# A change to a kernel

A Trainium2 kernel in raw Bass. Each change is traced through the code before it is run; then its result is given, and at the end why.

## The inputs

From the reference program:

~~~python
kernel_name = 'mk_dlrm_tower_d1_rec_r8_0ac960'
~~~

The reference program's inputs, by name, type and shape:

~~~text
dense_ctx: float32 [512, 16]
ids: int32 [512, 39]
tbl_0: float32 [125000, 16]
tbl_1: float32 [1250, 16]
tbl_2: float32 [12500, 16]
tbl_3: float32 [1000, 16]
tbl_4: float32 [1250, 16]
tbl_5: float32 [1250, 16]
tbl_6: float32 [1000, 16]
tbl_7: float32 [1000, 16]
tbl_8: float32 [12500, 16]
tbl_9: float32 [1000, 16]
tbl_10: float32 [12500, 16]
tbl_11: float32 [12500, 16]
tbl_12: float32 [125000, 16]
tbl_13: float32 [12500, 16]
tbl_14: float32 [1250, 16]
tbl_15: float32 [125000, 16]
tbl_16: float32 [12500, 16]
tbl_17: float32 [1000, 16]
tbl_18: float32 [12500, 16]
tbl_19: float32 [125000, 16]
tbl_20: float32 [1000, 16]
tbl_21: float32 [12500, 16]
tbl_22: float32 [12500, 16]
tbl_23: float32 [1250, 16]
tbl_24: float32 [125000, 16]
tbl_25: float32 [12500, 16]
tbl_26: float32 [1000, 16]
tbl_27: float32 [1000, 16]
tbl_28: float32 [12500, 16]
tbl_29: float32 [1250, 16]
tbl_30: float32 [1250, 16]
tbl_31: float32 [125000, 16]
tbl_32: float32 [1000, 16]
tbl_33: float32 [125000, 16]
tbl_34: float32 [12500, 16]
tbl_35: float32 [125000, 16]
tbl_36: float32 [1250, 16]
tbl_37: float32 [1000, 16]
tbl_38: float32 [125000, 16]
W_top1: float32 [272, 512]
b_top1: float32 [512]
W_top2: float32 [512, 256]
b_top2: float32 [256]
W_top3: float32 [256, 1]
L0_rec_w0: float32 [39, 39, 128]
L0_rec_w1: float32 [39, 64, 128]
L0_rec_w2: float32 [39, 64, 128]
L0_rec_b0: float32 [128]
L0_rec_b1: float32 [128]
L0_rec_b2: float32 [128]
~~~

## The kernel

This version passes the check below. Parts that the changes do not touch are left out, as marked.

~~~python
import concourse.bass as bass
from concourse import mybir
from contextlib import ExitStack
BATCH, FIELDS, DIM = 512, 39, 16
PART = 128
OUT = 128
KEEP = OUT // 2
SUB = 32
N = DIM * SUB
CHUNKS = BATCH // SUB
BY = PART // SUB
GATHERS = -(-FIELDS // BY)
ROT = FIELDS // 2 + 1
ROT_PER_TILE = PART // FIELDS
T0 = -(-ROT // ROT_PER_TILE)
TURN = FIELDS + 1
ROWS0 = ROT_PER_TILE * TURN
LAST0 = (ROT - (T0 - 1) * ROT_PER_TILE) * TURN
T1 = -(-FIELDS // 2)
SKEW = 11
LAST = T1 - 1
TIMES = 5
LINES = TIMES * FIELDS
GT = 2
G0 = -(-T0 // GT)
G1 = T1 // GT
SPLIT = {0: (1,), 1: (2, 4, 6, 8), 2: (2, 5, 8)}
GROUPS = {0: G0, 1: G1, 2: G1}
WHOLE_SLOTS = 4
RAW_SLOTS = 2
PART_SLOTS = 4
LAG = 2
SECTION = 4
SECTIONS = T1 // SECTION
STORES = 2 * BY
FOLDS = 3
H1, H2, DENSE = 512, 256, 16
def tiles_of(layer, g):
    return range(GT * g, min(T0 if layer == 0 else T1 - 1, GT * g + GT))
def whole_tiles(layer):
    return [t for g in range(GROUPS[layer]) if g not in SPLIT[layer] for t in tiles_of(layer, g)]
def split_tiles(layer):
    return [t for g in SPLIT[layer] for t in tiles_of(layer, g)]
def tower(nc, A, fields, out):
    fp32, fp32r, i32 = mybir.dt.float32, mybir.dt.float32r, mybir.dt.int32
    ALU, ACT = mybir.AluOpType, mybir.ActivationFunctionType
    RELU = ACT.Relu
    with ExitStack() as ctx:
        def sb(name, shape, dt=fp32):
            return ctx.enter_context(nc.sbuf_tensor(name, shape, dt))
        def bank(name):
            return ctx.enter_context(nc.psum_tensor(name, [PART, N], fp32))
        def sem(name):
            return ctx.enter_context(nc.semaphore(name))
        W = {n: len(whole_tiles(n)) for n in range(3)}
        P0, P1, P2 = (len(split_tiles(n)) for n in range(3))
        PARTS = P0 + P1 + P2 + 2
        w = [sb(f"w{n}", [PART, W[n], OUT]) for n in range(3)]
        w_high = sb("w_high", [PART, PARTS, OUT], fp32r)
        w_low = sb("w_low", [PART, PARTS, OUT], fp32r)
        wt3 = sb("wt3", [PART, H2 // PART])
        bias = sb("bias", [PART, 3])
        bt1 = sb("bt1", [PART, H1 // PART])
# ... lines 64 to 68 left out
        emb = [sb(f"emb{n}", [PART, GATHERS * DIM]) for n in range(2)]
        xt = sb("xt", [PART, 2, PART])
        rot = sb("rot", [PART, T0, N])
        rep = sb("rep", [ROWS0, N])
        bc = [sb(f"bc{n}", [PART, T1, N]) for n in range(2)]
        whole = sb("whole", [PART, WHOLE_SLOTS, GT, N])
        raw = sb("raw", [PART, RAW_SLOTS, GT, N])
        high = sb("high", [PART, PART_SLOTS, GT, N], fp32r)
        low = sb("low", [PART, PART_SLOTS, GT, N], fp32r)
        stack_raw = sb("stack_raw", [PART, N])
        stack = sb("stack", [PART, N], fp32r)
# ... lines 80 to 83 left out
        denseT = sb("denseT", [DENSE, BATCH])
        rows = bc[1][:, :, :].rearrange("p a n -> p (a n)").rearrange("p (t s) -> p t s", s=OUT)
        to_split = rows[:, 0:PARTS, :]
        w0_rev = rows[:, PARTS:PARTS + T0, :]
        wt1 = bc[0][:, 0:2, :]
        wt1_dense = bc[0][0:DENSE, 2, :]
        wt2 = bc[0][:, 3:5, :].rearrange("p a (b n) -> p (a b) n", n=H2)
# ... lines 91 to 94 left out
        xk = [bank(f"xk{n}") for n in range(2)]
        tp = bank("tp")
        top = [bank(f"top{n}") for n in range(2)]
        left0 = top[1][0:ROWS0, :]
        h1_banks = (top[0], top[1], tp, z[0])
        ids_in = sem("ids_in")
        w0_in = sem("w0_in")
# ... lines 102 to 108 left out
        w0_ready = sem("w0_ready")
        w_high_ready = sem("w_high_ready")
        w_low_ready = sem("w_low_ready")
        rows_ready = sem("rows_ready")
        gathered = [sem(f"gathered{n}") for n in range(2)]
        transposed = sem("transposed")
        xt_ready = sem("xt_ready")
        stored = sem("stored")
        rep_in = sem("rep_in")
        left_ready = sem("left_ready")
        rot_first = sem("rot_first")
        rot_rest = sem("rot_rest")
        bc_in = [[sem(f"bc_in{b}_{n}") for n in range(SECTIONS)] for b in range(2)]
        whole_ready = sem("whole_ready")
        whole_free = sem("whole_free")
        raw_ready = sem("raw_ready")
        high_ready = sem("high_ready")
        low_ready = sem("low_ready")
        parts_free = sem("parts_free")
        stack_ready = sem("stack_ready")
        stack_high = sem("stack_high")
        stack_low = sem("stack_low")
        stack_free = sem("stack_free")
# ... lines 132 to 143 left out
        written = sem("written")
        block = ctx.enter_context(nc.Block())
        CHUNK_ROWS = LINES * N
        ROWS = (ROWS0, PART, PART)
        PHASES = range(1, CHUNKS)
        IN = range(CHUNKS)
        STEPS = [(0, 0), (1, 0), (0, 1), (2, 0), (0, 2), (1, 1)]
        STEPS += [(layer, p + 2 - layer) for p in PHASES for layer in range(3) if p + 2 - layer in IN]
        EACH = [(layer, c, g) for layer, c in STEPS for g in range(GROUPS[layer])]
        WHOLE_NO = {x: n for n, x in enumerate(x for x in EACH if x[2] not in SPLIT[x[0]])}
        SPLIT_NO = {x: n for n, x in enumerate(x for x in EACH if x[2] in SPLIT[x[0]])}
        STACK_NO = {x: n for n, x in enumerate(x for x in STEPS if x[0])}
        FOLDED = [(0, 0), (1, 0), (0, 1), (0, 2), (1, 1)]
        FOLDED += [x for p in range(1, CHUNKS + 1) for x in ((2, p - 1), (0, p + 2), (1, p + 1)) if x[1] in IN]
        FOLD_NO = {x: n for n, x in enumerate(FOLDED)}
        PART_AT = {(layer, t): n for n, (layer, t) in enumerate((m, t) for m in range(3) for t in split_tiles(m))}
        WHOLE_AT = {(m, t): n for m in range(3) for n, t in enumerate(whole_tiles(m))}
        def wholes_to(layer, c, g):
            return max(WHOLE_NO[layer, c, h] for h in range(g + 1) if h not in SPLIT[layer]) + 1
        def splits_to(layer, c, g):
            return max(SPLIT_NO[layer, c, h] for h in range(g + 1) if h in SPLIT[layer]) + 1
        def layer0_read(engine, c):
            engine.wait_ge(whole_ready, wholes_to(0, c, G0 - 1))
            engine.wait_ge(raw_ready, splits_to(0, c, G0 - 1))
        def store_rows(queue, c, part):
            at, turns, again = c * CHUNK_ROWS, GATHERS * N, FIELDS * N
            first, width = (0, PART) if part == 0 else (PART // DIM, (GATHERS - PART // DIM) * DIM)
            for f in range(BY):
                if part and f == BY - 1:
                    width = (FIELDS - f * GATHERS - first) * DIM
                queue.dma_start(bass.AP(fields.tensor, at + f * turns + first * N, [[SUB, width], [again, TIMES], [1, SUB]]),
                                xt[0:width, part, None, f * SUB:(f + 1) * SUB].to_broadcast([width, TIMES, SUB])).then_inc(stored, 16)
        @block.sync
        def _(sp):
            sp.dma_start(ids_all[:, :, :], A["ids"]).then_inc(ids_in, 16)
            sp.dma_start(w[0][0:ROWS0, :, :], A["w0_whole"].rearrange("(t p) s -> p t s", p=ROWS0)).then_inc(w0_in, 16)
            sp.dma_start(to_split[0:ROWS0, 0:P0, :], A["w0_split"].rearrange("(t p) s -> p t s", p=ROWS0)).then_inc(w0_in, 16)
            sp.dma_start(w0_rev[0:ROWS0, :, :], A["w0_rev"].rearrange("(t p) s -> p t s", p=ROWS0)).then_inc(w0_in, 16)
            sp.dma_start(to_split[:, P0:PARTS, :], A["w12_split"].rearrange("(t p) s -> p t s", p=PART)).then_inc(split_in, 16)
            for layer in (1, 2):
                sp.dma_start(w[layer][:, :, :], A[f"w{layer}_whole"].rearrange("(t p) s -> p t s", p=PART)).then_inc(w12_in, 16)
# ... lines 185 to 190 left out
            def load_rotations(c):
                at = c * CHUNK_ROWS
                if c > 1:
                    sp.wait_ge(left_ready, c - 1)
                elif c:
                    layer0_read(sp, 0)
                for r in range(ROT_PER_TILE):
                    src = bass.AP(fields.tensor, at, [[N, TURN], [1, N]])
                    sp.dma_start(rep[r * TURN:(r + 1) * TURN, :], src).then_inc(rep_in, 16)
                if c > 1:
                    layer0_read(sp, c - 1)
                for first, last, arrived in ((0, GT, rot_first), (GT, T0, rot_rest)):
                    src = bass.AP(fields.tensor, at + first * ROT_PER_TILE * N, [[N, PART], [ROT_PER_TILE * N, last - first], [1, N]])
                    sp.dma_start(rot[:, first:last, :], src).then_inc(arrived, 16)
            def load_broadcasts(c, sections=range(SECTIONS)):
                at, b = c * CHUNK_ROWS, c % 2
                if c == 1:
                    sp.wait_ge(w0_ready, 2)
                    sp.wait_ge(w_high_ready, 2)
                    sp.wait_ge(w_low_ready, 2)
                for n in sections:
                    first, end = SECTION * n, min(LAST, SECTION * (n + 1))
                    if c >= 2:
                        g = (end - 1) // GT
                        sp.wait_ge(whole_ready, wholes_to(2, c - 2, g))
                        if g >= SPLIT[2][0]:
                            sp.wait_ge(raw_ready, splits_to(2, c - 2, g))
                    src = bass.AP(fields.tensor, at + (SKEW * first % FIELDS) * N, [[N, PART], [SKEW * N, end - first], [1, N]])
                    sp.dma_start(bc[b][:, first:end, :], src).then_inc(bc_in[b][n], 16)
                if SECTIONS - 1 not in sections:
                    return
                if c >= 2:
                    sp.wait_ge(stack_ready, STACK_NO[2, c - 2] + 1)
                for half in range(2):
                    src = bass.AP(fields.tensor, at + (SKEW * LAST % FIELDS) * N, [[N, KEEP], [1, N]])
                    sp.dma_start(bc[b][half * KEEP:(half + 1) * KEEP, LAST, :], src).then_inc(bc_in[b][SECTIONS - 1], 16)
# ... lines 227 to 250 left out
        def _(pool):
# ... lines 252 to 258 left out
            def gather(c):
                if c >= 2:
                    pool.wait_ge(transposed, c - 1)
                for j in range(GATHERS):
                    pool.indirect_dma_start(emb[c % 2][:, j * DIM:(j + 1) * DIM], None, A["tables"],
                                            bass.IndirectOffsetOnAxis(rows_all[:, c, j:j + 1], 0)).then_inc(gathered[c % 2], 16)
            def landed(c):
                pool.wait_ge(gathered[c % 2], (c // 2 + 1) * 16 * GATHERS)
            issued = {"folds": 0, "stacks": 0}
            def own_done():
                if issued["folds"]:
                    pool.wait_ge(folded, FOLDS * issued["folds"])
                if issued["stacks"]:
                    pool.wait_ge(stack_low, issued["stacks"])
            def stack_part(layer, c):
                own_done()
                pool.wait_ge(stack_high, STACK_NO[layer, c] + 1)
                pool.tensor_tensor(stack[KEEP:PART, :], stack_raw[KEEP:PART, :], stack[KEEP:PART, :], ALU.subtract).then_inc(stack_low, 1)
                issued["stacks"] += 1
            def fold(layer, c):
                n = FOLDS * FOLD_NO[layer, c]
                part = (slice(0, KEEP), slice(KEEP, PART), slice(0, PART))[layer]
                column = layer // 2
                src, width = direct[column], N // 2
                own_done()
                pool.wait_ge(d_ready[layer], c + 1)
                pool.tensor_tensor(halves[0][part, :], src[part, 0:width], src[part, width:2 * width], ALU.add).then_inc(d_free[layer], 1)
                pool.wait_ge(d_free[layer], c + 1)
                pool.tensor_tensor(halves[1][part, :], halves[0][part, 0:width // 2], halves[0][part, width // 2:width], ALU.add).then_inc(folded, 1)
                pool.wait_ge(folded, n + 1)
                pool.tensor_tensor(halves[2][part, :], halves[1][part, 0:width // 4], halves[1][part, width // 4:width // 2], ALU.add).then_inc(folded, 1)
                pool.wait_ge(folded, n + 2)
                pool.tensor_tensor(logits[part, column, c * SUB:(c + 1) * SUB], halves[2][part, 0:SUB], halves[2][part, SUB:2 * SUB], ALU.add).then_inc(folded, 1)
                issued["folds"] += 1
# ... lines 293 to 310 left out
            for p in range(1, CHUNKS + 1):
                if p + 4 in IN:
                    own_done()
                    gather(p + 4)
                    landed(p + 4)
                fold(2, p - 1)
                if p + 1 in IN:
                    stack_part(1, p + 1)
                if p + 2 in IN:
                    fold(0, p + 2)
# ... lines 321 to 325 left out
        def _(act):
# ... lines 327 to 334 left out
            def turned(c):
                act.wait_ge(transposed, c + 1)
                if c:
                    act.wait_ge(stored, c * 16 * STORES)
                rest = GATHERS * DIM - PART
                act.activation(xt[:, 0, :], tp[:, 0:PART], ACT.Copy).then_inc(xt_ready, 1)
                act.activation(xt[0:rest, 1, :], tp[0:rest, PART:2 * PART], ACT.Copy).then_inc(xt_ready, 1)
            def left_factor(c):
                act.wait_ge(rep_in, (c + 1) * 16 * ROT_PER_TILE)
                layer0_read(act, c - 1)
                act.activation(left0, rep[:, :], ACT.Copy).then_inc(left_ready, 1)
            def high_part(layer, c, g):
                k, m = SPLIT_NO[layer, c, g], ROWS[layer]
                act.wait_ge(raw_ready, k + 1)
                if k >= PART_SLOTS:
                    act.wait_ge(parts_free, k + 1 - PART_SLOTS)
                act.activation(high[0:m, k % PART_SLOTS], raw[0:m, k % RAW_SLOTS], ACT.Copy).then_inc(high_ready, 1)
            def stack_part(layer, c):
                n = STACK_NO[layer, c]
                act.wait_ge(stack_ready, n + 1)
                if n:
                    act.wait_ge(stack_free, n)
                act.activation(stack[:, :], stack_raw[:, :], ACT.Copy).then_inc(stack_high, 1)
            def kept(layer):
                for half in range(2):
                    act.activation(xk[layer][half * KEEP:(half + 1) * KEEP, :], z[layer][0:KEEP, :], RELU, bias=bias[0:KEEP, layer:layer + 1]).then_inc(x_ready[layer], 1)
            def layer0_out(c):
                act.wait_ge(whole_free, wholes_to(0, c, G0 - 1))
                if c:
                    act.wait_ge(d_free[0], c)
                act.activation(direct[0][0:KEEP, :], z[0][KEEP:OUT, :], RELU, bias=bias[KEEP:OUT, 0:1]).then_inc(d_ready[0], 1)
                if c:
                    act.wait_ge(stack_ready, STACK_NO[1, c - 1] + 1)
                kept(0)
            def layer1_direct(c):
                act.wait_ge(stack_free, STACK_NO[1, c] + 1)
                if c:
                    act.wait_ge(d_free[1], c)
                act.activation(direct[0][KEEP:OUT, :], z[1][KEEP:OUT, :], RELU, bias=bias[KEEP:OUT, 1:2]).then_inc(d_ready[1], 1)
            def layer1_kept(c):
                if c:
                    act.wait_ge(stack_ready, STACK_NO[2, c - 1] + 1)
                kept(1)
            def layer2_out(c):
                act.wait_ge(stack_free, STACK_NO[2, c] + 1)
                if c:
                    act.wait_ge(d_free[2], c)
                act.activation(direct[1][:, :], z[2][:, :], RELU, bias=bias[:, 2:3]).then_inc(d_ready[2], 1)
            act.wait_ge(small_in, 64)
            act.wait_ge(dense_t, 1)
            act.activation(denseT[:, :], top[0][0:DENSE, :], ACT.Copy).then_inc(dense_ready, 1)
            act.wait_ge(w0_ready, 2)
            act.activation(w_high[0:ROWS0, 0:P0, :], to_split[0:ROWS0, 0:P0, :], ACT.Copy).then_inc(w_high_ready, 1)
            act.wait_ge(split_in, 16)
            act.activation(w_high[:, P0:PARTS, :], to_split[:, P0:PARTS, :], ACT.Copy).then_inc(w_high_ready, 1)
            turned(0)
            act.wait_ge(xt_ready, 2)
            store_rows(act, 0, 1)
            turned(1)
            for g in SPLIT[0]:
                high_part(0, 0, g)
            layer0_out(0)
            for g in SPLIT[1]:
                high_part(1, 0, g)
            stack_part(1, 0)
# ... lines 400 to 402 left out
            turned(2)
            for g in SPLIT[0]:
                high_part(0, 1, g)
            layer0_out(1)
            for g in SPLIT[2]:
                high_part(2, 0, g)
            stack_part(2, 0)
            left_factor(2)
            for g in SPLIT[0]:
                high_part(0, 2, g)
            high_part(1, 1, SPLIT[1][0])
            turned(3)
            for g in SPLIT[1][1:]:
                high_part(1, 1, g)
# ... lines 417 to 421 left out
            for p in range(1, CHUNKS + 1):
                if p + 2 in IN:
                    for g in SPLIT[0]:
                        high_part(0, p + 2, g)
                layer2_out(p - 1)
                if p + 1 in IN:
                    high_part(1, p + 1, SPLIT[1][0])
                if p + 3 in IN:
                    turned(p + 3)
# ... lines 431 to 458 left out
            act.activation(y, xk[0][0:1, :], ACT.Copy).then_inc(y_ready, 1)
        @block.vector
        def _(dve):
            dve.wait_ge(w0_in, 48)
            nc.vector.tensor_tensor(w[0][0:ROWS0, :, :], w[0][0:ROWS0, :, :], w0_rev[0:ROWS0, 0:W[0], :], ALU.add).then_inc(w0_ready, 1)
            nc.vector.tensor_tensor(to_split[0:ROWS0, 0:P0, :], to_split[0:ROWS0, 0:P0, :], w0_rev[0:ROWS0, W[0]:T0, :], ALU.add).then_inc(w0_ready, 1)
            dve.wait_ge(w_high_ready, 1)
            dve.wait_ge(w0_ready, 2)
            nc.vector.tensor_tensor(w_low[0:ROWS0, 0:P0, :], to_split[0:ROWS0, 0:P0, :], w_high[0:ROWS0, 0:P0, :], ALU.subtract).then_inc(w_low_ready, 1)
            dve.wait_ge(split_in, 16)
            dve.wait_ge(w_high_ready, 2)
            nc.vector.tensor_tensor(w_low[:, P0:PARTS, :], to_split[:, P0:PARTS, :], w_high[:, P0:PARTS, :], ALU.subtract).then_inc(w_low_ready, 1)
            pending = []
            def low_part(layer, c, g):
                k, m = SPLIT_NO[layer, c, g], ROWS[layer]
                dve.wait_ge(high_ready, k + 1)
                nc.vector.tensor_tensor(low[0:m, k % PART_SLOTS], raw[0:m, k % RAW_SLOTS], high[0:m, k % PART_SLOTS], ALU.subtract).then_inc(low_ready, 1)
            def lows(age):
                for x in pending:
                    x[0] += 1
                while pending and pending[0][0] >= age:
                    low_part(*pending.pop(0)[1])
            def product(layer, c, g, left, right):
                m = ROWS[layer]
                if g in SPLIT[layer]:
                    k = SPLIT_NO[layer, c, g]
                    if k >= RAW_SLOTS:
                        dve.wait_ge(low_ready, k + 1 - RAW_SLOTS)
                    nc.vector.tensor_tensor(raw[0:m, k % RAW_SLOTS], left, right, ALU.mult).then_inc(raw_ready, 1)
                    pending.append([-1, (layer, c, g)])
                else:
                    n = WHOLE_NO[layer, c, g]
                    if n >= WHOLE_SLOTS:
                        dve.wait_ge(whole_free, n + 1 - WHOLE_SLOTS)
                    tiles = tiles_of(layer, g)
                    rows = LAST0 if layer == 0 and T0 - 1 in tiles else m
                    nc.vector.tensor_tensor(whole[0:rows, n % WHOLE_SLOTS, 0:len(tiles)], left, right, ALU.mult).then_inc(whole_ready, 1)
            def layer0(c):
                if c:
                    dve.wait_ge(left_ready, c)
                else:
                    dve.wait_ge(rep_in, 16 * ROT_PER_TILE)
                left = left0 if c else rep
                dve.wait_ge(rot_first, (c + 1) * 16)
                for g in range(G0):
                    if g == 1:
                        dve.wait_ge(rot_rest, (c + 1) * 16)
                    tiles = tiles_of(0, g)
                    m = LAST0 if T0 - 1 in tiles else ROWS0
                    product(0, c, g, rot[0:m, tiles[0]:tiles[-1] + 1, :], left[0:m, None, :].to_broadcast([m, len(tiles), N]))
                    lows(LAG)
            def fields_layer(layer, c):
                b, x = c % 2, xk[layer - 1]
                dve.wait_ge(x_ready[layer - 1], 2 * (c + 1))
                for g in range(G1):
                    if layer == 1 and g % (SECTION // GT) == 0:
                        n = g // (SECTION // GT)
                        dve.wait_ge(bc_in[b][n], (c // 2 + 1) * (16 if n < SECTIONS - 1 else 48))
                    tiles = tiles_of(layer, g)
                    product(layer, c, g, bc[b][:, tiles[0]:tiles[-1] + 1, :], x[:, None, :].to_broadcast([PART, len(tiles), N]))
                    lows(LAG)
                n = STACK_NO[layer, c]
                if n:
                    dve.wait_ge(stack_low, n)
                nc.vector.tensor_tensor(stack_raw[:, :], bc[b][:, LAST, :], x[:, :], ALU.mult).then_inc(stack_ready, 1)
                lows(LAG)
# ... lines 525 to 531 left out
        def _(pe):
            def transposes(c):
                pe.wait_ge(gathered[c % 2], (c // 2 + 1) * 16 * GATHERS)
                if c:
                    pe.wait_ge(xt_ready, 2 * c)
                nc.tensor.transpose(tp[:, 0:PART], emb[c % 2][:, 0:PART], ident[:, :])
                rest = GATHERS * DIM - PART
                nc.tensor.transpose(tp[0:rest, PART:2 * PART], emb[c % 2][:, PART:PART + rest], ident[:, :]).then_inc(transposed, 1)
            def split_group(layer, c, g):
                k, m = SPLIT_NO[layer, c, g], ROWS[layer]
                pe.wait_ge(low_ready, k + 1)
                for u, t in enumerate(tiles_of(layer, g)):
                    n, out_z = PART_AT[layer, t], z[layer][:, :]
                    nc.tensor.matmul(out_z, w_high[0:m, n, :], high[0:m, k % PART_SLOTS, u], start=False, stop=False)
                    nc.tensor.matmul(out_z, w_low[0:m, n, :], high[0:m, k % PART_SLOTS, u], start=False, stop=False)
                    ins = nc.tensor.matmul(out_z, w_high[0:m, n, :], low[0:m, k % PART_SLOTS, u], start=False, stop=False)
                ins.then_inc(parts_free, 1)
            def whole_group(layer, c, g):
                k = WHOLE_NO[layer, c, g]
                pe.wait_ge(whole_ready, k + 1)
                for u, t in enumerate(tiles_of(layer, g)):
                    m = LAST0 if layer == 0 and t == T0 - 1 else ROWS[layer]
                    ins = nc.tensor.matmul(z[layer][:, :], w[layer][0:m, WHOLE_AT[layer, t], :], whole[0:m, k % WHOLE_SLOTS, u],
                                           start=(t == 0), stop=(layer == 0 and t == T0 - 1))
                ins.then_inc(whole_free, 1)
            def stacked(layer, c):
                n = PARTS - 3 + layer
                pe.wait_ge(stack_low, STACK_NO[layer, c] + 1)
                nc.tensor.matmul(z[layer][:, :], w_high[:, n, :], stack[:, :], start=False, stop=False)
                nc.tensor.matmul(z[layer][:, :], w_low[:, n, :], stack[:, :], start=False, stop=True).then_inc(stack_free, 1)
            def one_layer(layer, c):
                if c:
                    pe.wait_ge(d_ready[layer], c)
                    if layer < 2:
                        pe.wait_ge(x_ready[layer], 2 * c)
                for g in range(GROUPS[layer]):
                    if g in SPLIT[layer]:
                        split_group(layer, c, g)
                    else:
                        whole_group(layer, c, g)
                    if (layer, c, g) == (0, 0, 0):
                        transposes(1)
                if layer:
                    stacked(layer, c)
            pe.wait_ge(ident_ready, 1)
            pe.wait_ge(small_in, 64)
            for j in range(BATCH // PART):
                ins = nc.tensor.transpose(top[0][0:DENSE, j * PART:(j + 1) * PART], dense[:, j, :], ident[:, :])
            ins.then_inc(dense_t, 1)
            transposes(0)
            pe.wait_ge(w0_ready, 2)
            pe.wait_ge(w12_in, 32)
            pe.wait_ge(w_low_ready, 2)
            for layer, c in STEPS:
                one_layer(layer, c)
                if layer and c == 0:
# ... lines 588 to 621 left out
def kernel(**inputs):
# ... lines 623 to 627 left out
    given = {k: _np.ascontiguousarray(v) for k, v in inputs.items()
             if k not in ("L0_rec_w0", "L0_rec_w1", "L0_rec_w2", "ids") and not k.startswith("tbl_")}
# ... lines 630 to 638 left out
    base[0:FIELDS] = starts[0:FIELDS]
    given["base"] = _np.repeat(base.reshape(BY, GATHERS), SUB, axis=0)
    w0 = _np.asarray(inputs["L0_rec_w0"])
    r, i = _np.arange(ROT)[:, None], _np.arange(FIELDS)[None, :]
    j = (i + r) % FIELDS
    fwd, rev = _np.zeros((2, T0 * ROT_PER_TILE, TURN, OUT), w0.dtype)
    fwd[0:ROT, 0:FIELDS] = w0[i + 0 * r, j]
    rev[1:ROT, 0:FIELDS] = w0[j, i + 0 * r][1:]
    fwd, rev = fwd.reshape(T0, ROWS0, OUT), rev.reshape(T0, ROWS0, OUT)
    given["w0_whole"] = _np.ascontiguousarray(fwd[whole_tiles(0)].reshape(-1, OUT))
    given["w0_split"] = _np.ascontiguousarray(fwd[split_tiles(0)].reshape(-1, OUT))
    given["w0_rev"] = _np.ascontiguousarray(rev[whole_tiles(0) + split_tiles(0)].reshape(-1, OUT))
    t, p = _np.arange(T1)[:, None], _np.arange(PART)[None, :]
    p = _np.where(t == LAST, p % KEEP, p)
    field, channel = (SKEW * t + p) % FIELDS, p % KEEP
# ... lines 654 to 658 left out
    for name, a in given.items():
        arrays["in_" + name] = a
        aps[name] = nc.dram_tensor("in_" + name, a.shape, _mybir.dt.from_np(a.dtype), kind="ExternalInput").ap()
    fields = nc.dram_tensor("fields", (CHUNKS * LINES * N,), _mybir.dt.float32).ap()
    out = nc.dram_tensor("out_y", (BATCH, 1), _mybir.dt.float32, kind="ExternalOutput").ap()
# ... lines 664 to 667 left out
~~~

## The check

Each version is built for the chip and then run in the instruction-level simulator with its race detector on. The run must end, and the outputs must be finite and agree with the reference within bounds. A version can fail by a data race, a semaphore race, a deadlock, NaN or inf, wrong values, a read of memory that it has not written, or a refusal by the build. The simulator fills memory that was never written with NaN and refuses most reads of bytes that still belong to an earlier tile.

## Change 1, to the kernel above

~~~diff
--- before.py
+++ after.py
@@ -10,12 +10,13 @@
 CHUNKS = BATCH // SUB
 BY = PART // SUB
 GATHERS = -(-FIELDS // BY)
-ROT = FIELDS // 2 + 1
-ROT_PER_TILE = PART // FIELDS
-T0 = -(-ROT // ROT_PER_TILE)
-TURN = FIELDS + 1
-ROWS0 = ROT_PER_TILE * TURN
-LAST0 = (ROT - (T0 - 1) * ROT_PER_TILE) * TURN
+RUNS0 = ((0, 6), (FIELDS, 10), (2 * FIELDS, 37), (3 * FIELDS, 0))
+RIGHT0 = (10, 11, 12, 13, 28, 29)
+T0 = len(RIGHT0)
+REST = ((11, 11, 17), (11, 10, 18))
+REST_ROWS = sum(length for _, _, length in REST)
+COPIES = 3
+REST_LOW = slice(KEEP, KEEP + REST_ROWS)
 T1 = -(-FIELDS // 2)
 SKEW = 11
 LAST = T1 - 1
@@ -30,6 +31,8 @@
 RAW_SLOTS = 2
 PART_SLOTS = 4
 LAG = 2
+REST_BY_VECTOR = 3
+REST_AFTER = (1, 7)
 SECTION = 4
 SECTIONS = T1 // SECTION
 STORES = 2 * BY
@@ -37,6 +40,8 @@
 H1, H2, DENSE = 512, 256, 16
 def tiles_of(layer, g):
     return range(GT * g, min(T0 if layer == 0 else T1 - 1, GT * g + GT))
+def left0_field(p):
+    return (p + [distance for first, distance in RUNS0 if first <= p][-1]) % FIELDS
 def whole_tiles(layer):
     return [t for g in range(GROUPS[layer]) if g not in SPLIT[layer] for t in tiles_of(layer, g)]
 def split_tiles(layer):
@@ -56,8 +61,8 @@
         P0, P1, P2 = (len(split_tiles(n)) for n in range(3))
         PARTS = P0 + P1 + P2 + 2
         w = [sb(f"w{n}", [PART, W[n], OUT]) for n in range(3)]
-        w_high = sb("w_high", [PART, PARTS, OUT], fp32r)
-        w_low = sb("w_low", [PART, PARTS, OUT], fp32r)
+        w_high = sb("w_high", [PART, PARTS + 1, OUT], fp32r)
+        w_low = sb("w_low", [PART, PARTS + 1, OUT], fp32r)
         wt3 = sb("wt3", [PART, H2 // PART])
         bias = sb("bias", [PART, 3])
         bt1 = sb("bt1", [PART, H1 // PART])
@@ -69,7 +74,8 @@
         emb = [sb(f"emb{n}", [PART, GATHERS * DIM]) for n in range(2)]
         xt = sb("xt", [PART, 2, PART])
         rot = sb("rot", [PART, T0, N])
-        rep = sb("rep", [ROWS0, N])
+        rest = sb("rest", [PART, 2, N])
+        rep = sb("rep", [PART, N])
         bc = [sb(f"bc{n}", [PART, T1, N]) for n in range(2)]
         whole = sb("whole", [PART, WHOLE_SLOTS, GT, N])
         raw = sb("raw", [PART, RAW_SLOTS, GT, N])
@@ -84,7 +90,8 @@
         denseT = sb("denseT", [DENSE, BATCH])
         rows = bc[1][:, :, :].rearrange("p a n -> p (a n)").rearrange("p (t s) -> p t s", s=OUT)
         to_split = rows[:, 0:PARTS, :]
-        w0_rev = rows[:, PARTS:PARTS + T0, :]
+        w0_rev = rows[:, PARTS:PARTS + T0 + 2, :]
+        rest_w = rows[:, PARTS + T0 + 2:PARTS + T0 + 4, :]
         wt1 = bc[0][:, 0:2, :]
         wt1_dense = bc[0][0:DENSE, 2, :]
         wt2 = bc[0][:, 3:5, :].rearrange("p a (b n) -> p (a b) n", n=H2)
@@ -95,7 +102,7 @@
         xk = [bank(f"xk{n}") for n in range(2)]
         tp = bank("tp")
         top = [bank(f"top{n}") for n in range(2)]
-        left0 = top[1][0:ROWS0, :]
+        left0 = top[1][:, :]
         h1_banks = (top[0], top[1], tp, z[0])
         ids_in = sem("ids_in")
         w0_in = sem("w0_in")
@@ -109,6 +116,7 @@
         w0_ready = sem("w0_ready")
         w_high_ready = sem("w_high_ready")
         w_low_ready = sem("w_low_ready")
+        rest_w_ready = sem("rest_w_ready")
         rows_ready = sem("rows_ready")
         gathered = [sem(f"gathered{n}") for n in range(2)]
         transposed = sem("transposed")
@@ -118,6 +126,7 @@
         left_ready = sem("left_ready")
         rot_first = sem("rot_first")
         rot_rest = sem("rot_rest")
+        rest_in = sem("rest_in")
         bc_in = [[sem(f"bc_in{b}_{n}") for n in range(SECTIONS)] for b in range(2)]
         whole_ready = sem("whole_ready")
         whole_free = sem("whole_free")
@@ -144,7 +153,6 @@
         written = sem("written")
         block = ctx.enter_context(nc.Block())
         CHUNK_ROWS = LINES * N
-        ROWS = (ROWS0, PART, PART)
         PHASES = range(1, CHUNKS)
         IN = range(CHUNKS)
         STEPS = [(0, 0), (1, 0), (0, 1), (2, 0), (0, 2), (1, 1)]
@@ -152,7 +160,8 @@
         EACH = [(layer, c, g) for layer, c in STEPS for g in range(GROUPS[layer])]
         WHOLE_NO = {x: n for n, x in enumerate(x for x in EACH if x[2] not in SPLIT[x[0]])}
         SPLIT_NO = {x: n for n, x in enumerate(x for x in EACH if x[2] in SPLIT[x[0]])}
-        STACK_NO = {x: n for n, x in enumerate(x for x in STEPS if x[0])}
+        STACK_NO = {x: n for n, x in enumerate(STEPS)}
+        REST_BEHIND = {STEPS[n + 1]: x[1] for n, x in enumerate(STEPS[:-1]) if x[0] == 0 and x[1]}
         FOLDED = [(0, 0), (1, 0), (0, 1), (0, 2), (1, 1)]
         FOLDED += [x for p in range(1, CHUNKS + 1) for x in ((2, p - 1), (0, p + 2), (1, p + 1)) if x[1] in IN]
         FOLD_NO = {x: n for n, x in enumerate(FOLDED)}
@@ -165,6 +174,15 @@
         def layer0_read(engine, c):
             engine.wait_ge(whole_ready, wholes_to(0, c, G0 - 1))
             engine.wait_ge(raw_ready, splits_to(0, c, G0 - 1))
+            engine.wait_ge(stack_ready, STACK_NO[0, c] + 1)
+        def load_rest(queue, c):
+            for copy in range(COPIES):
+                row = copy * REST_ROWS
+                for field, distance, length in REST:
+                    for side, first in enumerate((field, field + distance)):
+                        src = bass.AP(fields.tensor, c * CHUNK_ROWS + first * N, [[N, length], [1, N]])
+                        queue.dma_start(rest[row:row + length, side, :], src).then_inc(rest_in, 16)
+                    row += length
         def store_rows(queue, c, part):
             at, turns, again = c * CHUNK_ROWS, GATHERS * N, FIELDS * N
             first, width = (0, PART) if part == 0 else (PART // DIM, (GATHERS - PART // DIM) * DIM)
@@ -176,9 +194,10 @@
         @block.sync
         def _(sp):
             sp.dma_start(ids_all[:, :, :], A["ids"]).then_inc(ids_in, 16)
-            sp.dma_start(w[0][0:ROWS0, :, :], A["w0_whole"].rearrange("(t p) s -> p t s", p=ROWS0)).then_inc(w0_in, 16)
-            sp.dma_start(to_split[0:ROWS0, 0:P0, :], A["w0_split"].rearrange("(t p) s -> p t s", p=ROWS0)).then_inc(w0_in, 16)
-            sp.dma_start(w0_rev[0:ROWS0, :, :], A["w0_rev"].rearrange("(t p) s -> p t s", p=ROWS0)).then_inc(w0_in, 16)
+            sp.dma_start(w[0][:, :, :], A["w0_whole"].rearrange("(t p) s -> p t s", p=PART)).then_inc(w0_in, 16)
+            sp.dma_start(to_split[:, 0:P0, :], A["w0_split"].rearrange("(t p) s -> p t s", p=PART)).then_inc(w0_in, 16)
+            sp.dma_start(rest_w, A["w0_rest"].rearrange("(t p) s -> p t s", p=PART)).then_inc(w0_in, 16)
+            sp.dma_start(w0_rev, A["w0_rev"].rearrange("(t p) s -> p t s", p=PART)).then_inc(w0_in, 16)
             sp.dma_start(to_split[:, P0:PARTS, :], A["w12_split"].rearrange("(t p) s -> p t s", p=PART)).then_inc(split_in, 16)
             for layer in (1, 2):
                 sp.dma_start(w[layer][:, :, :], A[f"w{layer}_whole"].rearrange("(t p) s -> p t s", p=PART)).then_inc(w12_in, 16)
@@ -194,20 +213,22 @@
                     sp.wait_ge(left_ready, c - 1)
                 elif c:
                     layer0_read(sp, 0)
-                for r in range(ROT_PER_TILE):
-                    src = bass.AP(fields.tensor, at, [[N, TURN], [1, N]])
-                    sp.dma_start(rep[r * TURN:(r + 1) * TURN, :], src).then_inc(rep_in, 16)
+                for (first, distance), (end, _) in zip(RUNS0, RUNS0[1:] + ((PART, 0),)):
+                    src = bass.AP(fields.tensor, at + (first + distance) % FIELDS * N, [[N, end - first], [1, N]])
+                    sp.dma_start(rep[first:end, :], src).then_inc(rep_in, 16)
                 if c > 1:
                     layer0_read(sp, c - 1)
-                for first, last, arrived in ((0, GT, rot_first), (GT, T0, rot_rest)):
-                    src = bass.AP(fields.tensor, at + first * ROT_PER_TILE * N, [[N, PART], [ROT_PER_TILE * N, last - first], [1, N]])
-                    sp.dma_start(rot[:, first:last, :], src).then_inc(arrived, 16)
+                for t in range(0, T0, GT):
+                    src = bass.AP(fields.tensor, at + RIGHT0[t] * N, [[N, PART], [(RIGHT0[t + 1] - RIGHT0[t]) * N, GT], [1, N]])
+                    sp.dma_start(rot[:, t:t + GT, :], src).then_inc(rot_rest if t else rot_first, 16)
+                if c:
+                    load_rest(sp, c)
             def load_broadcasts(c, sections=range(SECTIONS)):
                 at, b = c * CHUNK_ROWS, c % 2
                 if c == 1:
-                    sp.wait_ge(w0_ready, 2)
-                    sp.wait_ge(w_high_ready, 2)
-                    sp.wait_ge(w_low_ready, 2)
+                    sp.wait_ge(w0_ready, 3)
+                    sp.wait_ge(w_high_ready, 3)
+                    sp.wait_ge(w_low_ready, 3)
                 for n in sections:
                     first, end = SECTION * n, min(LAST, SECTION * (n + 1))
                     if c >= 2:
@@ -271,10 +292,11 @@
                 if issued["stacks"]:
                     pool.wait_ge(stack_low, issued["stacks"])
             def stack_part(layer, c):
+                n, lower = STACK_NO[layer, c], slice(KEEP, PART) if layer else REST_LOW
                 own_done()
-                pool.wait_ge(stack_high, STACK_NO[layer, c] + 1)
-                pool.tensor_tensor(stack[KEEP:PART, :], stack_raw[KEEP:PART, :], stack[KEEP:PART, :], ALU.subtract).then_inc(stack_low, 1)
-                issued["stacks"] += 1
+                pool.wait_ge(stack_high, n + 1)
+                pool.tensor_tensor(stack[lower, :], stack_raw[lower, :], stack[lower, :], ALU.subtract).then_inc(stack_low, 1)
+                issued["stacks"] = n + 1
             def fold(layer, c):
                 n = FOLDS * FOLD_NO[layer, c]
                 part = (slice(0, KEEP), slice(KEEP, PART), slice(0, PART))[layer]
@@ -314,6 +336,8 @@
                     gather(p + 4)
                     landed(p + 4)
                 fold(2, p - 1)
+                if p + 2 in IN:
+                    stack_part(0, p + 2)
                 if p + 1 in IN:
                     stack_part(1, p + 1)
                 if p + 2 in IN:
@@ -340,15 +364,15 @@
                 act.activation(xt[:, 0, :], tp[:, 0:PART], ACT.Copy).then_inc(xt_ready, 1)
                 act.activation(xt[0:rest, 1, :], tp[0:rest, PART:2 * PART], ACT.Copy).then_inc(xt_ready, 1)
             def left_factor(c):
-                act.wait_ge(rep_in, (c + 1) * 16 * ROT_PER_TILE)
+                act.wait_ge(rep_in, (c + 1) * 16 * len(RUNS0))
                 layer0_read(act, c - 1)
                 act.activation(left0, rep[:, :], ACT.Copy).then_inc(left_ready, 1)
             def high_part(layer, c, g):
-                k, m = SPLIT_NO[layer, c, g], ROWS[layer]
+                k = SPLIT_NO[layer, c, g]
                 act.wait_ge(raw_ready, k + 1)
                 if k >= PART_SLOTS:
                     act.wait_ge(parts_free, k + 1 - PART_SLOTS)
-                act.activation(high[0:m, k % PART_SLOTS], raw[0:m, k % RAW_SLOTS], ACT.Copy).then_inc(high_ready, 1)
+                act.activation(high[:, k % PART_SLOTS], raw[:, k % RAW_SLOTS], ACT.Copy).then_inc(high_ready, 1)
             def stack_part(layer, c):
                 n = STACK_NO[layer, c]
                 act.wait_ge(stack_ready, n + 1)
@@ -359,7 +383,7 @@
                 for half in range(2):
                     act.activation(xk[layer][half * KEEP:(half + 1) * KEEP, :], z[layer][0:KEEP, :], RELU, bias=bias[0:KEEP, layer:layer + 1]).then_inc(x_ready[layer], 1)
             def layer0_out(c):
-                act.wait_ge(whole_free, wholes_to(0, c, G0 - 1))
+                act.wait_ge(stack_free, STACK_NO[0, c] + 1)
                 if c:
                     act.wait_ge(d_free[0], c)
                 act.activation(direct[0][0:KEEP, :], z[0][KEEP:OUT, :], RELU, bias=bias[KEEP:OUT, 0:1]).then_inc(d_ready[0], 1)
@@ -384,15 +408,21 @@
             act.wait_ge(dense_t, 1)
             act.activation(denseT[:, :], top[0][0:DENSE, :], ACT.Copy).then_inc(dense_ready, 1)
             act.wait_ge(w0_ready, 2)
-            act.activation(w_high[0:ROWS0, 0:P0, :], to_split[0:ROWS0, 0:P0, :], ACT.Copy).then_inc(w_high_ready, 1)
+            act.activation(w_high[:, 0:P0, :], to_split[:, 0:P0, :], ACT.Copy).then_inc(w_high_ready, 1)
+            act.wait_ge(w0_ready, 3)
+            act.activation(w_high[:, PARTS, :], rest_w[:, 0, :], ACT.Copy)
+            act.activation(w_low[:, PARTS, :], rest_w[:, 1, :], ACT.Copy).then_inc(w_high_ready, 1)
             act.wait_ge(split_in, 16)
             act.activation(w_high[:, P0:PARTS, :], to_split[:, P0:PARTS, :], ACT.Copy).then_inc(w_high_ready, 1)
             turned(0)
             act.wait_ge(xt_ready, 2)
             store_rows(act, 0, 1)
-            turned(1)
+            act.wait_ge(stored, 16 * STORES)
+            load_rest(act, 0)
             for g in SPLIT[0]:
                 high_part(0, 0, g)
+            turned(1)
+            stack_part(0, 0)
             layer0_out(0)
             for g in SPLIT[1]:
                 high_part(1, 0, g)
@@ -403,6 +433,7 @@
             turned(2)
             for g in SPLIT[0]:
                 high_part(0, 1, g)
+            stack_part(0, 1)
             layer0_out(1)
             for g in SPLIT[2]:
                 high_part(2, 0, g)
@@ -410,6 +441,7 @@
             left_factor(2)
             for g in SPLIT[0]:
                 high_part(0, 2, g)
+            stack_part(0, 2)
             high_part(1, 1, SPLIT[1][0])
             turned(3)
             for g in SPLIT[1][1:]:
@@ -424,6 +456,8 @@
                     for g in SPLIT[0]:
                         high_part(0, p + 2, g)
                 layer2_out(p - 1)
+                if p + 2 in IN:
+                    stack_part(0, p + 2)
                 if p + 1 in IN:
                     high_part(1, p + 1, SPLIT[1][0])
                 if p + 3 in IN:
@@ -459,54 +493,69 @@
             act.activation(y, xk[0][0:1, :], ACT.Copy).then_inc(y_ready, 1)
         @block.vector
         def _(dve):
-            dve.wait_ge(w0_in, 48)
-            nc.vector.tensor_tensor(w[0][0:ROWS0, :, :], w[0][0:ROWS0, :, :], w0_rev[0:ROWS0, 0:W[0], :], ALU.add).then_inc(w0_ready, 1)
-            nc.vector.tensor_tensor(to_split[0:ROWS0, 0:P0, :], to_split[0:ROWS0, 0:P0, :], w0_rev[0:ROWS0, W[0]:T0, :], ALU.add).then_inc(w0_ready, 1)
+            dve.wait_ge(w0_in, 64)
+            nc.vector.tensor_tensor(w[0][:, :, :], w[0][:, :, :], w0_rev[:, 0:W[0], :], ALU.add).then_inc(w0_ready, 1)
+            nc.vector.tensor_tensor(to_split[:, 0:P0, :], to_split[:, 0:P0, :], w0_rev[:, W[0]:T0, :], ALU.add).then_inc(w0_ready, 1)
+            nc.vector.tensor_tensor(rest_w, rest_w, w0_rev[:, T0:T0 + 2, :], ALU.add).then_inc(w0_ready, 1)
             dve.wait_ge(w_high_ready, 1)
             dve.wait_ge(w0_ready, 2)
-            nc.vector.tensor_tensor(w_low[0:ROWS0, 0:P0, :], to_split[0:ROWS0, 0:P0, :], w_high[0:ROWS0, 0:P0, :], ALU.subtract).then_inc(w_low_ready, 1)
+            nc.vector.tensor_tensor(w_low[:, 0:P0, :], to_split[:, 0:P0, :], w_high[:, 0:P0, :], ALU.subtract).then_inc(w_low_ready, 1)
+            dve.wait_ge(w_high_ready, 2)
+            dve.wait_ge(w0_ready, 3)
+            nc.vector.tensor_tensor(w_low[:, PARTS, :], rest_w[:, 1, :], w_low[:, PARTS, :], ALU.subtract).then_inc(w_low_ready, 1)
+            dve.wait_ge(w_low_ready, 2)
+            nc.vector.tensor_tensor(w_high[:, PARTS, :], w_high[:, PARTS, :], w_low[:, PARTS, :], ALU.add).then_inc(rest_w_ready, 1)
             dve.wait_ge(split_in, 16)
-            dve.wait_ge(w_high_ready, 2)
+            dve.wait_ge(w_high_ready, 3)
             nc.vector.tensor_tensor(w_low[:, P0:PARTS, :], to_split[:, P0:PARTS, :], w_high[:, P0:PARTS, :], ALU.subtract).then_inc(w_low_ready, 1)
             pending = []
             def low_part(layer, c, g):
-                k, m = SPLIT_NO[layer, c, g], ROWS[layer]
+                k = SPLIT_NO[layer, c, g]
                 dve.wait_ge(high_ready, k + 1)
-                nc.vector.tensor_tensor(low[0:m, k % PART_SLOTS], raw[0:m, k % RAW_SLOTS], high[0:m, k % PART_SLOTS], ALU.subtract).then_inc(low_ready, 1)
+                nc.vector.tensor_tensor(low[:, k % PART_SLOTS], raw[:, k % RAW_SLOTS], high[:, k % PART_SLOTS], ALU.subtract).then_inc(low_ready, 1)
             def lows(age):
                 for x in pending:
                     x[0] += 1
                 while pending and pending[0][0] >= age:
                     low_part(*pending.pop(0)[1])
             def product(layer, c, g, left, right):
-                m = ROWS[layer]
                 if g in SPLIT[layer]:
                     k = SPLIT_NO[layer, c, g]
                     if k >= RAW_SLOTS:
                         dve.wait_ge(low_ready, k + 1 - RAW_SLOTS)
-                    nc.vector.tensor_tensor(raw[0:m, k % RAW_SLOTS], left, right, ALU.mult).then_inc(raw_ready, 1)
+                    nc.vector.tensor_tensor(raw[:, k % RAW_SLOTS], left, right, ALU.mult).then_inc(raw_ready, 1)
                     pending.append([-1, (layer, c, g)])
                 else:
                     n = WHOLE_NO[layer, c, g]
                     if n >= WHOLE_SLOTS:
                         dve.wait_ge(whole_free, n + 1 - WHOLE_SLOTS)
                     tiles = tiles_of(layer, g)
-                    rows = LAST0 if layer == 0 and T0 - 1 in tiles else m
-                    nc.vector.tensor_tensor(whole[0:rows, n % WHOLE_SLOTS, 0:len(tiles)], left, right, ALU.mult).then_inc(whole_ready, 1)
+                    nc.vector.tensor_tensor(whole[:, n % WHOLE_SLOTS, 0:len(tiles)], left, right, ALU.mult).then_inc(whole_ready, 1)
             def layer0(c):
                 if c:
                     dve.wait_ge(left_ready, c)
                 else:
-                    dve.wait_ge(rep_in, 16 * ROT_PER_TILE)
+                    dve.wait_ge(rep_in, 16 * len(RUNS0))
                 left = left0 if c else rep
                 dve.wait_ge(rot_first, (c + 1) * 16)
                 for g in range(G0):
                     if g == 1:
-                        dve.wait_ge(rot_rest, (c + 1) * 16)
+                        dve.wait_ge(rot_rest, (c + 1) * 16 * (G0 - 1))
                     tiles = tiles_of(0, g)
-                    m = LAST0 if T0 - 1 in tiles else ROWS0
-                    product(0, c, g, rot[0:m, tiles[0]:tiles[-1] + 1, :], left[0:m, None, :].to_broadcast([m, len(tiles), N]))
+                    product(0, c, g, rot[:, tiles[0]:tiles[-1] + 1, :], left[:, None, :].to_broadcast([PART, len(tiles), N]))
                     lows(LAG)
+                n = STACK_NO[0, c]
+                if n:
+                    dve.wait_ge(stack_low, n)
+                dve.wait_ge(rest_in, (c + 1) * 16 * COPIES * len(REST) * 2)
+                nc.vector.tensor_tensor(stack_raw[:, :], rest[:, 0, :], rest[:, 1, :], ALU.mult).then_inc(stack_ready, 1)
+                lows(LAG)
+                if c == 0:
+                    rest_low(0)
+            def rest_low(c):
+                n = STACK_NO[0, c]
+                dve.wait_ge(stack_high, n + 1)
+                nc.vector.tensor_tensor(stack[REST_LOW, :], stack_raw[REST_LOW, :], stack[REST_LOW, :], ALU.subtract).then_inc(stack_low, 1)
             def fields_layer(layer, c):
                 b, x = c % 2, xk[layer - 1]
                 dve.wait_ge(x_ready[layer - 1], 2 * (c + 1))
@@ -517,6 +566,8 @@
                     tiles = tiles_of(layer, g)
                     product(layer, c, g, bc[b][:, tiles[0]:tiles[-1] + 1, :], x[:, None, :].to_broadcast([PART, len(tiles), N]))
                     lows(LAG)
+                    if g == 0 and (layer, c) in REST_BEHIND and REST_BEHIND[layer, c] < REST_BY_VECTOR:
+                        rest_low(REST_BEHIND[layer, c])
                 n = STACK_NO[layer, c]
                 if n:
                     dve.wait_ge(stack_low, n)
@@ -538,27 +589,29 @@
                 rest = GATHERS * DIM - PART
                 nc.tensor.transpose(tp[0:rest, PART:2 * PART], emb[c % 2][:, PART:PART + rest], ident[:, :]).then_inc(transposed, 1)
             def split_group(layer, c, g):
-                k, m = SPLIT_NO[layer, c, g], ROWS[layer]
+                k = SPLIT_NO[layer, c, g]
                 pe.wait_ge(low_ready, k + 1)
                 for u, t in enumerate(tiles_of(layer, g)):
                     n, out_z = PART_AT[layer, t], z[layer][:, :]
-                    nc.tensor.matmul(out_z, w_high[0:m, n, :], high[0:m, k % PART_SLOTS, u], start=False, stop=False)
-                    nc.tensor.matmul(out_z, w_low[0:m, n, :], high[0:m, k % PART_SLOTS, u], start=False, stop=False)
-                    ins = nc.tensor.matmul(out_z, w_high[0:m, n, :], low[0:m, k % PART_SLOTS, u], start=False, stop=False)
+                    nc.tensor.matmul(out_z, w_high[:, n, :], high[:, k % PART_SLOTS, u], start=False, stop=False)
+                    nc.tensor.matmul(out_z, w_low[:, n, :], high[:, k % PART_SLOTS, u], start=False, stop=False)
+                    ins = nc.tensor.matmul(out_z, w_high[:, n, :], low[:, k % PART_SLOTS, u], start=False, stop=False)
                 ins.then_inc(parts_free, 1)
             def whole_group(layer, c, g):
                 k = WHOLE_NO[layer, c, g]
                 pe.wait_ge(whole_ready, k + 1)
                 for u, t in enumerate(tiles_of(layer, g)):
-                    m = LAST0 if layer == 0 and t == T0 - 1 else ROWS[layer]
-                    ins = nc.tensor.matmul(z[layer][:, :], w[layer][0:m, WHOLE_AT[layer, t], :], whole[0:m, k % WHOLE_SLOTS, u],
-                                           start=(t == 0), stop=(layer == 0 and t == T0 - 1))
+                    ins = nc.tensor.matmul(z[layer][:, :], w[layer][:, WHOLE_AT[layer, t], :], whole[:, k % WHOLE_SLOTS, u],
+                                           start=(t == 0), stop=False)
                 ins.then_inc(whole_free, 1)
             def stacked(layer, c):
                 n = PARTS - 3 + layer
                 pe.wait_ge(stack_low, STACK_NO[layer, c] + 1)
                 nc.tensor.matmul(z[layer][:, :], w_high[:, n, :], stack[:, :], start=False, stop=False)
                 nc.tensor.matmul(z[layer][:, :], w_low[:, n, :], stack[:, :], start=False, stop=True).then_inc(stack_free, 1)
+            def rest_of(c):
+                pe.wait_ge(stack_low, STACK_NO[0, c] + 1)
+                nc.tensor.matmul(z[0][:, :], w_high[:, PARTS, :], stack[:, :], start=False, stop=True).then_inc(stack_free, 1)
             def one_layer(layer, c):
                 if c:
                     pe.wait_ge(d_ready[layer], c)
@@ -571,8 +624,14 @@
                         whole_group(layer, c, g)
                     if (layer, c, g) == (0, 0, 0):
                         transposes(1)
+                    if (layer, c) in REST_BEHIND:
+                        other = REST_BEHIND[layer, c]
+                        if g == REST_AFTER[other >= REST_BY_VECTOR]:
+                            rest_of(other)
                 if layer:
                     stacked(layer, c)
+                elif c == 0:
+                    rest_of(0)
             pe.wait_ge(ident_ready, 1)
             pe.wait_ge(small_in, 64)
             for j in range(BATCH // PART):
@@ -581,7 +640,8 @@
             transposes(0)
             pe.wait_ge(w0_ready, 2)
             pe.wait_ge(w12_in, 32)
-            pe.wait_ge(w_low_ready, 2)
+            pe.wait_ge(w_low_ready, 3)
+            pe.wait_ge(rest_w_ready, 1)
             for layer, c in STEPS:
                 one_layer(layer, c)
                 if layer and c == 0:
@@ -639,15 +699,31 @@
     base[0:FIELDS] = starts[0:FIELDS]
     given["base"] = _np.repeat(base.reshape(BY, GATHERS), SUB, axis=0)
     w0 = _np.asarray(inputs["L0_rec_w0"])
-    r, i = _np.arange(ROT)[:, None], _np.arange(FIELDS)[None, :]
-    j = (i + r) % FIELDS
-    fwd, rev = _np.zeros((2, T0 * ROT_PER_TILE, TURN, OUT), w0.dtype)
-    fwd[0:ROT, 0:FIELDS] = w0[i + 0 * r, j]
-    rev[1:ROT, 0:FIELDS] = w0[j, i + 0 * r][1:]
-    fwd, rev = fwd.reshape(T0, ROWS0, OUT), rev.reshape(T0, ROWS0, OUT)
+    fwd, rev = _np.zeros((2, T0, PART, OUT), w0.dtype)
+    rest_fwd, rest_rev = _np.zeros((2, 2, PART, OUT), w0.dtype)
+    met = set()
+    def place(i, j, to_fwd, to_rev, at):
+        to_fwd[at] = w0[i, j]
+        if i != j:
+            to_rev[at] = w0[j, i]
+        met.add((min(i, j), max(i, j)))
+    for t in range(T0):
+        for p in range(PART):
+            i, j = left0_field(p), (p + RIGHT0[t]) % FIELDS
+            if (min(i, j), max(i, j)) not in met:
+                place(i, j, fwd, rev, (t, p))
+    for copy in range(COPIES):
+        row = copy * REST_ROWS
+        for first, distance, length in REST:
+            for i in range(first, first + length):
+                low = copy and not REST_LOW.start <= row < REST_LOW.stop
+                place(i, i + distance, rest_fwd, rest_rev, (int(low), row))
+                row += 1
+    assert len(met) == FIELDS * (FIELDS + 1) // 2
     given["w0_whole"] = _np.ascontiguousarray(fwd[whole_tiles(0)].reshape(-1, OUT))
     given["w0_split"] = _np.ascontiguousarray(fwd[split_tiles(0)].reshape(-1, OUT))
-    given["w0_rev"] = _np.ascontiguousarray(rev[whole_tiles(0) + split_tiles(0)].reshape(-1, OUT))
+    given["w0_rest"] = rest_fwd.reshape(-1, OUT)
+    given["w0_rev"] = _np.concatenate([rev[whole_tiles(0) + split_tiles(0)], rest_rev]).reshape(-1, OUT)
     t, p = _np.arange(T1)[:, None], _np.arange(PART)[None, :]
     p = _np.where(t == LAST, p % KEEP, p)
     field, channel = (SKEW * t + p) % FIELDS, p % KEEP
~~~

### Trace

1. The diff in order.
- Constants: ROT, ROT_PER_TILE, TURN, ROWS0 and LAST0 go. RUNS0, RIGHT0 (T0 = 6), REST, REST_ROWS, COPIES, REST_LOW, REST_BY_VECTOR and REST_AFTER come.
- `w_high` and `w_low` gain slot PARTS. New `rest` is [PART, 2, N]. `rep` and `left0` become 128 rows, `rot` 6 tiles.
- `w0_rev` gains 2 slots, and `rest_w` aliases two slots of bc[1].
- New semaphores `rest_w_ready` and `rest_in`. STACK_NO now numbers layer 0 too. REST_BEHIND is new.
- `layer0_read` also waits `stack_ready`. `load_rest` is new.
- Sync: full 128-row weight loads, four runs for `rep`, three pair loads for `rot`, `load_rest` for c > 0.
- Pool: `stack_part` takes layer 0 over REST_LOW.
- Scalar: copies for the rest weights, `load_rest(act, 0)`, `turned(1)` moved, and `stack_part(0, c)` calls.
- Vector: rest weight splitting, the rest product into `stack_raw`, and `rest_low`.
- Tensor: `rest_of`, and `stop` changed in `whole_group`.
- Host: `place` fills fwd, rev and the rest weights.

2. Sizes. T0 = 6 and GT = 2 give G0 = 3. SPLIT[0] = (1,) gives P0 = 2 and W[0] = 4. T1 = 20, so layers 1 and 2 have 19 tiles in 10 groups. P1 = 8, P2 = 6, PARTS = 2 + 8 + 6 + 2 = 18. bc[1] holds 20*512/128 = 80 slots. `rest_w` ends at 18 + 6 + 4 = 28, inside it. `w0_rev[:, T0:T0 + 2, :]` matches the host concatenation of 6 tiles and 2 rest slots. The semaphore wait rises to 64 for four loads. This closes.

3. `rep` runs: (0,6), (39,10), (78,37), (117,0), ends 39, 78, 117, 128. The lengths 39, 39, 39 and 11 cover rows 0 to 127. There are four transfers of 16, matching `16 * len(RUNS0)`. The sources start at fields 6, 10, 37 and 0 modulo 39; the 195 repeated lines leave room. `rot` reads RIGHT0 pairs (10,11), (12,13), (28,29); the last row is 29 + 127 = 156 < 195. The `rot_rest` count is two transfers per chunk, matching `16 * (G0 - 1)`.

4. Does the rest arithmetic cover all three split products? REST_ROWS = 17 + 18 = 35 and REST_LOW is rows 64 to 98.
- Copy 0, rows 0 to 34: high weight with high data.
- REST_LOW modulo 35 is entries 29..34 (rows 64..69) and 0..28 (rows 70..98): high weight with low data.
- Rows 35..63 and 99..104 are entries 0..28 and 29..34: low weight with high data, by `low = copy and not ...`.
So each of the 35 products gets its three terms. The arithmetic closes.

5. Rest weights. ACT copies slot 0 of `rest_w` to `w_high[:, PARTS]` and slot 1 to `w_low[:, PARTS]`. Vector waits `w_high_ready` 2, subtracts the rounded slot, waits `w_low_ready` 2, adds into `w_high`, and raises `rest_w_ready`. PE waits it. The first ACT copy has no increment of its own, but the second follows it in a strict FIFO queue, as the Trainium skill says of ScalarE. The order between rounds is kept: `w_high_ready` 3 comes only after split_in. The unused weight rows are zeros from `_np.zeros`.

6. Who writes `rest` before its first read? `load_rest` runs `row = copy * REST_ROWS` and writes `rest[row:row + length, side, :]`.
- copy 0: rows 0..16, 17..34.
- copy 1: rows 35..51, 52..69.
- copy 2: rows 70..86, 87..104.
The last row written is 104, for both sides. `rest = sb("rest", [PART, 2, N])` has 128 rows. The consumer is `nc.vector.tensor_tensor(stack_raw[:, :], rest[:, 0, :], rest[:, 1, :], ALU.mult)`, over all 128 partitions. Rows 105..127 are therefore read as well.

7. Could another line fill rows 105..127? `rest` is a new name, so a write under it must be an added line. The added lines naming the tensor are the allocation, the DMA in `load_rest` and this multiply. No memset is added. The hunk offsets run without a gap (+21 at old line 271, +22 at 314, +24 at 340), so no hunk is hidden between them. No old tensor is viewed as `rest`. The suspicion stands: 23 partitions of both operands are never written.

8. Follow it. Memory never written holds NaN. `stack_raw[105:128]` = NaN * NaN = NaN at c = 0. ACT copies `stack_raw[:, :]` into `stack[:, :]`, NaN included. `rest_low` touches only rows 64..98. `rest_of` then multiplies `w_high[:, PARTS, :]` by `stack[:, :]` over all 128 rows. The weights there are 0, yet 0 * NaN is NaN, and the contraction puts it in every column of z[0]. The failure is on every schedule, unless something stops the run before it.

9. Does anything hang before the first rest product? ACT waits `stored, 16 * STORES` = 128. It issues four part-1 stores itself before waiting. The other four are in left-out lines, by the name `store_rows`; they cannot be confirmed. Then `load_rest(act, 0)` gives 12 transfers, 192, matching `(c + 1) * 16 * COPIES * len(REST) * 2`. `turned(1)` needs transposed 2, issued after PE's group 0 of layer 0, which needs only `whole_ready`. `high_part(0,0,1)` precedes it and needs only `raw_ready`. Vector's `lows` at the end of layer0(0): the pending group 1 goes -1, 0, 1, 2 after the stack product, so low_part is issued and its `high_ready` 1 is available. No cycle.

10. Stack numbering: (0,0)=0, (1,0)=1, (0,1)=2, (2,0)=3, (0,2)=4, (1,1)=5, (0,3)=6, (1,2)=7, (2,1)=8. Vector lowers 0, 2 and 4. Pool lowers the rest, with `issued["stacks"] = n + 1`, an absolute count that includes Vector's. In (2,0), `rest_low(1)` follows group 0 and precedes the closing wait `stack_low` 3. PE's `rest_of(1)` follows group 1. For a middle trip, Pool does `stack_part(0, 3)` after fold(2,0), ACT does it after layer2_out(0), and PE takes it after group 7 of (1,2), step 7. At p = 13, the last with a layer-0 chunk, both queues still have the pair for (0,15). No cycle appears.

11. Overwriting `rest`: `load_rest(sp, c)` follows `layer0_read(sp, c - 1)`, which now waits `stack_ready` for (0, c-1). For c = 1 the first branch does the same. No race. `rest_in` passes from ACT to sync only after Vector has consumed 192.

12. Space: `rot` loses 2048 bytes, `w0` 512; `rest` adds 4096 and the weight slots 1024. Net growth is 2560 bytes. Several allocations are left out, so the total cannot be formed.

13. Weighing. The certain fault is rows 105..127 of `rest`, multiplied at c = 0 and contracted into z[0]. The forecast is NaN at the first rest product, carried on to the logits; the hidden space total is only a possible earlier refusal.

Verdict before the run: it produces NaN or inf (chance of passing: 4 in 100).

### Result

The version read memory that it had not written, or went out of bounds.

~~~text
RuntimeError: Attempt to read data for sbuf tensor rest (id: 23) accessed memory that's partially uninitialized
~~~

## Trying a fix

Steps 6 to 8 found it: the message names `rest` as partially uninitialized, and `load_rest` ends at row 104 of 128. A repair must supply either data or a limit. Only 105 rows carry terms, so limiting the product, its copy and its matmul needs no new ordering.

~~~diff
--- before.py
+++ after.py
@@ -17,4 +17,5 @@
 REST_ROWS = sum(length for _, _, length in REST)
 COPIES = 3
+REST_ALL = COPIES * REST_ROWS
 REST_LOW = slice(KEEP, KEEP + REST_ROWS)
 T1 = -(-FIELDS // 2)
@@ -379,5 +380,6 @@
                 if n:
                     act.wait_ge(stack_free, n)
-                act.activation(stack[:, :], stack_raw[:, :], ACT.Copy).then_inc(stack_high, 1)
+                m = PART if layer else REST_ALL
+                act.activation(stack[0:m, :], stack_raw[0:m, :], ACT.Copy).then_inc(stack_high, 1)
             def kept(layer):
                 for half in range(2):
@@ -549,5 +551,5 @@
                     dve.wait_ge(stack_low, n)
                 dve.wait_ge(rest_in, (c + 1) * 16 * COPIES * len(REST) * 2)
-                nc.vector.tensor_tensor(stack_raw[:, :], rest[:, 0, :], rest[:, 1, :], ALU.mult).then_inc(stack_ready, 1)
+                nc.vector.tensor_tensor(stack_raw[0:REST_ALL, :], rest[0:REST_ALL, 0, :], rest[0:REST_ALL, 1, :], ALU.mult).then_inc(stack_ready, 1)
                 lows(LAG)
                 if c == 0:
@@ -612,5 +614,5 @@
             def rest_of(c):
                 pe.wait_ge(stack_low, STACK_NO[0, c] + 1)
-                nc.tensor.matmul(z[0][:, :], w_high[:, PARTS, :], stack[:, :], start=False, stop=True).then_inc(stack_free, 1)
+                nc.tensor.matmul(z[0][:, :], w_high[0:REST_ALL, PARTS, :], stack[0:REST_ALL, :], start=False, stop=True).then_inc(stack_free, 1)
             def one_layer(layer, c):
                 if c:
~~~

All three layer-0 uses now stop at row 104, where the 12 transfers stop, and `REST_LOW` ends at 98. The omitted weight rows are zero, so no term is lost. Layers 1 and 2 still write and read all 128 rows. No semaphore count or allocation changes. The remaining risk is a deadlock, a race or wrong values later in the run, in the order of `stack_part` and `layer0_out`, part of which is left out. Chance of passing: 85 in 100.

The patched version passed the check.

The pass confirms that the reported read was the only fault this check found; the patched version was not run on a chip. The patch cures the fault: layer 0's rest step no longer uses a row that `load_rest` does not fill. It adds no wait and gives up no part of the change. `rest` still has 128 rows, of which 23 now stay unused. The three narrowed uses were tested together, so none is proven alone.

## Why change 1 failed

The check's own rule decides the case: a Vector read of SBUF memory that was never written is refused, whatever weight its value would meet later. Before the change `stack_raw` was formed only in layers 1 and 2, from tile `LAST` of `bc`, whose two halves of `KEEP` rows fill all 128 partitions, and from `xk`, which `kept` fills in two halves as well. The new layer-0 product took over that full width without a full load.

Harm on a chip is unclear. `_np.zeros` makes the slot-PARTS weights of the unfilled rows zero, so leftovers with a finite product add nothing, while an inf or NaN would spoil every row of z[0] in its column.

The trace in hindsight. The cause was right, the way of failing was not. Steps 6 and 7 decided it. Step 8, "`stack_raw[105:128]` = NaN * NaN = NaN at c = 0", is false for this run: the simulator refused the read of `rest`, so no product was formed. Step 13, "NaN at the first rest product, carried on to the logits", is false likewise. Step 1's "`w0_rev` gains 2 slots" miscounts: T0 falls from 7 to 6, so the view grows from 7 slots to 8.

The failing run had already been built, which settles the space doubt of step 12. The patched version's pass settles, for the simulator, the rest arithmetic of step 4 and the waits of steps 9 to 11. Step 9 rested on left-out stores, and step 10's "Pool lowers the rest" partly on left-out pool lines. Step 5 leaned on FIFO queue order for the first, unsignalled weight copy; its completion on a chip stays unsettled.

To carry over. When a change adds a tensor filled by several partial writes, list the rows and columns they cover and compare them with those of each read that follows. Zero weights do not excuse unwritten rows, and here the simulator refused the read itself before any NaN could spread.
